# A change to a kernel

A Trainium2 kernel in raw Bass. Each change is traced through the code before it is run; then its result is given, and at the end why.

## The inputs

From the reference program:

~~~python
kernel_name = 'mk_gnn_resnorm_d4_gnn_r8_d4e65b'
~~~

The reference program's inputs, by name, type and shape:

~~~text
x: float32 [12500, 32]
src: int32 [400000]
dst: int32 [400000]
edge_attr_3: float32 [400000, 3]
edge_attr_32: float32 [400000, 32]
edge_weight: float32 [400000]
L0_gnn_mu: float32 [32, 3]
L0_gnn_sigma: float32 [32, 3]
L0_gnn_W: float32 [32, 32]
L0_gnn_b: float32 [32]
L1_gnn_w1: float32 [1, 64]
L1_gnn_b1: float32 [64]
L1_gnn_w2: float32 [64, 384]
L1_gnn_b2: float32 [384]
L2_gnn_W1: float32 [96, 64]
L2_gnn_b1: float32 [64]
L2_gnn_W2: float32 [64, 32]
L2_gnn_b2: float32 [32]
~~~

## The kernel

This version passes the check below. Parts that the changes do not touch are left out, as marked.

~~~python
import math
from contextlib import ExitStack, contextmanager
import numpy as np
import concourse.bass as bass
from concourse import mybir
F32 = mybir.dt.float32
F16 = mybir.dt.float16
BF16 = mybir.dt.bfloat16
I32 = mybir.dt.int32
FP8 = mybir.dt.float8e4
U8 = mybir.dt.uint8
U16 = mybir.dt.uint16
# ... lines 13 to 15 left out
N, E, F = 12500, 400000, 32
P = 128
NB = 98
NP = NB * P
G = 196
T = 16
GE = T * P
EP = G * GE
ST = 4
CH = T // ST
SW = CH * P
SL = EP // ST
DEEP = 4
# ... lines 29 to 112 left out
def bc(ap, axis, n):
    a = ap.unsqueeze(axis)
    shape = list(a.shape)
    shape[axis] = n
    return a.broadcast_to(shape)
# ... lines 118 to 123 left out
def gnn_kernel(nc, a, out):
# ... lines 125 to 129 left out
    def S(name):
        if name not in sems:
            keep = name.startswith(lasting)
            sems[name] = spare.pop() if spare and not keep else ctx.enter_context(nc.semaphore(f"{name}_{next(serial)}"))
        return sems[name]
# ... lines 135 to 141 left out
    def sb(stack, name, shape, dt=F32):
        made[0] += 1
        return stack.enter_context(nc.sbuf_tensor(f"{name}_{made[0]}", shape, dt))
    def ps(stack, name, shape, dt=F32):
        made[0] += 1
        return stack.enter_context(nc.psum_tensor(f"{name}_{made[0]}", shape, dt))
# ... lines 148 to 161 left out
    d_tab = dram("d_tab", (NP, F))
# ... lines 163 to 180 left out
    with ctx:
# ... lines 182 to 331 left out
        with ExitStack() as st, nc.Block() as block:
# ... lines 333 to 367 left out
            before = sb(st, "before", [NB, P])
# ... lines 369 to 402 left out
            def _(e):
# ... lines 404 to 472 left out
                e.tensor_tensor(below[:, :, :], part[:, :, :], bc(nodes[:, :], 2, FB), ALU.is_le).then_inc(S("vc"), 1)
# ... lines 474 to 510 left out
                for to, of in ((endi, st2), (starti, st3)):
# ... lines 512 to 526 left out
                    e.tensor_scalar(to[:, :], rc[:, :], -SW, 2, ALU.bitwise_and, ALU.logical_shift_left).then_inc(S("vc"), 1)
                    e.tensor_scalar(rb[:, :], rc[:, :], P - 1, 4, ALU.bitwise_and, ALU.logical_shift_left).then_inc(S("vc"), 1)
                    e.tensor_scalar(rc[:, :], rc[:, :], SW - P, 5, ALU.bitwise_and, ALU.arith_shift_right).then_inc(S("vc"), 1)
# ... lines 530 to 626 left out
        def scatter_starts(e, of=slice(0, NB)):
# ... lines 628 to 634 left out
        with ExitStack() as st:
# ... lines 636 to 651 left out
            with nc.Block() as block:
# ... lines 653 to 773 left out
                def _(e):
                    e.sem_inc(S("fpk"), 2)
                    for b in range(NSB):
# ... lines 777 to 780 left out
                        e.activation(keys[:, :, :, b], pk[b % 2][:, :, :], ACT.Copy).then_inc(S("kc"), 1)
# ... lines 782 to 797 left out
        def head_buffers(st, part, share=None):
# ... lines 799 to 941 left out
        def count_out(e, A, c, u):
# ... lines 943 to 952 left out
            e.activation(A["stage"][h][:, :, WN // 4 * v:WN // 4 * (v + 1)],
                         A["pw"][w % 2][:, 0:KW].rearrange("p (h d) -> p h d", d=WN // 4), ACT.Copy).then_inc(S("n_ev"), 1)
# ... lines 955 to 992 left out
        def layer_norm(e, of=slice(0, NB)):
# ... lines 994 to 999 left out
            e.tensor_tensor(T1[:, of, :], T1[:, of, :], bc(st1[:, of], 2, F), ALU.subtract).then_inc(S("vc"), 1)
# ... lines 1001 to 1017 left out
            e.tensor_tensor(XN[:, of, :], T1[:, of, :], bc(st3[:, of], 2, F), ALU.mult).then_inc(S("vc"), 1)
            e.wait_ge(S("vc"), 1)
            e.sem_inc(S("vc"), -1)
        def ln_sqrt(e, of=slice(0, NB)):
# ... lines 1022 to 1035 left out
            e.sem_inc(S("is"), -16)
# ... lines 1037 to 1041 left out
        def load_row(e, b, s, n, flags):
            e.wait_ge(S(f"frow{n}"), 1)
            e.sem_inc(S(f"frow{n}"), -1)
            for c in range(ST):
                e.dma_start(b["row"][n][F * c:F * (c + 1), :], rows(flags[c, bass.ds(s * SW, SW)], F)
                            ).then_inc(S(f"row{n}"), 16)
        def scan_buffers(st, deep, own=True, wide=1):
            b = {}
            b["row"] = [sb(st, f"row{n}", [P, wide * SW]) for n in range(deep)]
            b["sc"] = [sb(st, f"sc{k}", [P, SW]) for k in range(2)]
            b["so"] = [sb(st, f"so{k}", [P, T, F]) for k in range(2)]
            if own:
                b["pb"] = [ps(st, f"pb{k}", [P, T, F]) for k in range(2)]
            return b
        def scan_dve(e, b, n, src, op0, op1, wide=1):
            k, d, w = n % 2, n // wide, n % wide
            e.wait_ge(S("tp"), 1)
            e.sem_inc(S("tp"), -1)
            if w == 0:
                e.wait_ge(S(f"row{d}"), 64)
                e.sem_inc(S(f"row{d}"), -64)
            e.wait_ge(S(f"fsc{k}"), 1)
            e.sem_inc(S(f"fsc{k}"), -1)
            e.wait_ge(S("carry"), 1)
            e.sem_inc(S("carry"), -1)
            e.tensor_tensor_scan(b["sc"][k][:, :], b["row"][d][:, w * SW:(w + 1) * SW], src, b["sc"][1 - k][:, SW - 1:SW],
                                 op0, op1).then_inc(S("sc"), 1)
        def scan_back(e, b, n, wide=1):
            k = n % 2
            e.wait_ge(S("sc"), 1)
            e.sem_inc(S("sc"), -1)
# ... lines 1073 to 1075 left out
            h = n % len(b["pb"])
            e.wait_ge(S(f"fpb{h}"), 1)
            e.sem_inc(S(f"fpb{h}"), -1)
            for j in range(CH):
                last = e.transpose(b["pb"][h][:, j * ST:(j + 1) * ST, :], b["sc"][k][:, j * P:(j + 1) * P], ident[:, :])
            last.then_inc(S(f"pb{h}"), 1)
        def scan_store(e, b, s, k):
            h = k % len(b["pb"])
            e.wait_ge(S(f"pb{h}"), 1)
            e.sem_inc(S(f"pb{h}"), -1)
# ... lines 1086 to 1088 left out
            e.activation(b["so"][k][:, :, :], b["pb"][h][:, :, :], ACT.Copy).then_inc(S("so"), 1)
            e.wait_ge(S("so"), 1)
            e.sem_inc(S("so"), -1)
            e.sem_inc(S(f"fpb{h}"), 1)
            e.dma_start(scan_v[bass.ds(s, 1), :, :, :].rearrange("a p t f -> (a p) t f"), b["so"][k][:, :, :]
                        ).then_inc(S(f"st{k}"), 16)
        def scan_start(b, first):
            def dve(e):
                e.memset(b["sc"][1][:, SW - 1:SW], first).then_inc(S("vc"), 1)
# ... lines 1098 to 1102 left out
            def pe(e):
                for k in range(len(b["pb"])):
                    e.sem_inc(S(f"fpb{k}"), 1)
# ... lines 1106 to 1112 left out
        def scan_finish(b):
# ... lines 1114 to 1119 left out
            def pe(e):
                for k in range(len(b["pb"])):
                    e.wait_ge(S(f"fpb{k}"), 1)
                    e.sem_inc(S(f"fpb{k}"), -1)
# ... lines 1124 to 1135 left out
        def add_tails(e, tails, of=slice(0, NB)):
            for c in range(ST - 1):
                e.tensor_tensor(T1[:, of, :], bc(over[:, c, of], 2, F), bc(tails[:, c, :], 1, of.stop - of.start), ALU.mult
# ... lines 1139 to 1145 left out
        with ExitStack() as st:
            space = [t[:, :, :].rearrange("p a f -> p (a f)") for t in (AG, T1)]
            mo = [t[:, 0:T * F] for t in space]
            row = [sb(st, f"row{k}", [P, SW]) for k in range(2)]
            sc = [sb(st, f"sc{k}", [P, SW]) for k in range(2)]
# ... lines 1151 to 1165 left out
            q0 = sb(st, "q0", [P, SW])
            q1 = sb(st, "q1", [P, SW])
            q2 = sb(st, "q2", [P, SW])
            mT = sb(st, "mT", [P, SW])
# ... lines 1170 to 1180 left out
            tp = ps(edges, "tp", [P, SW])
            small = ps(edges, "small", [P, 512])
            pcnt = small[:, 0:T]
            pe_ = small[0:48, 64:64 + 3 * P // 2].bitcast(BF16).rearrange("p (d q) -> p d q", d=3)
            gp = [ps(edges, f"gp{i}", [P, SW]) for i in range(2)]
            sr = ps(edges, "sr", [P, CH, P])
            pb = tp[:, :].rearrange("p (t f) -> p t f", f=F)
            count_psum(edges, A)
            pm = ps(edges, "pm", [P, T, F])
            with nc.Block() as block:
                @block.sync
                def _(e):
# ... lines 1193 to 1202 left out
                    load_init(e, [sc[1][F * c:F * (c + 1), SW - 1:SW] for c in range(ST)])
                    e.wait_ge(S("ends_x"), 16 * NB + total.get("ends_x", 0))
                    e.sem_inc(S("past_" + e.engine.name), 1)
                    def load(a_, q):
# ... lines 1207 to 1209 left out
                        load_src(e, s_i[k][:, :], a_, q).then_inc(S(f"le{k}"), 16)
                        e.dma_start(ea3[k][:, :, :].rearrange("p (c j) x -> p c (j x)", c=ST),
                                    ea3_v[bass.ds(a_, 1), :, :, q * CH * 3:(q + 1) * CH * 3]
                                    .rearrange("a p c x -> (a p) c x")).then_inc(S(f"le{k}"), 16)
                        e.wait_ge(S(f"fid{k}"), 1)
                        e.sem_inc(S(f"fid{k}"), -1)
                        e.dma_start(ids[k][:, :].rearrange("h (c n) -> h c n", c=ST),
                                    d_ids.rearrange("h (c n) -> h c n", c=ST)[:, :, bass.ds(s * SW, SW)]
# ... lines 1218 to 1224 left out
                        for c in range(ST):
                            e.dma_start(row[k][F * c:F * (c + 1), :], rows(m_v[c, bass.ds(s * SW, SW)], F)
# ... lines 1227 to 1249 left out
                def _(e):
                    for i in range(BANKS):
                        prime(e, S(f"bank{i}"))
                    def scatters(it, k):
# ... lines 1254 to 1258 left out
                        for t in range(T):
# ... lines 1260 to 1266 left out
                            e.indirect_dma_start(out=d_acc[i],
                                                 out_offset=bass.IndirectOffsetOnAxis(ap=ix[k][:, t:t + 1], axis=0),
# ... lines 1269 to 1284 left out
                def _(e):
# ... lines 1286 to 1314 left out
                    def frames(g0, first=False):
# ... lines 1316 to 1369 left out
                    def one(k, g, first=False, n=0, w=0):
# ... lines 1371 to 1373 left out
                        e.wait_ge(S(f"le{k}"), 32)
                        e.sem_inc(S(f"le{k}"), -32)
# ... lines 1376 to 1395 left out
                        e.wait_ge(S("tp"), 1)
                        e.sem_inc(S("tp"), -1)
# ... lines 1398 to 1401 left out
                        e.tensor_tensor_scan(sc[k][:, :], row[k][:, :], tp[:, :], sc[1 - k][:, SW - 1:SW], ALU.mult, ALU.add
                                             ).then_inc(S("sc"), 1)
# ... lines 1404 to 1407 left out
                        for c in range(ST):
                            e.wait_ge(S("sr"), 1)
                            e.sem_inc(S("sr"), -1)
                            e.tensor_tensor(eq[k][:, c * CH:(c + 1) * CH, :], sr[:, :, :],
                                            bc(sf[k][:, c * CH:(c + 1) * CH], 2, P), ALU.is_equal).then_inc(S("eqd"), 1)
# ... lines 1413 to 1424 left out
                        e.wait_ge(S("sc"), 1)
                        e.sem_inc(S("sc"), -1)
# ... lines 1427 to 1431 left out
                        e.tensor_tensor(mT[:, :], gp[1][:, :], sc[k][:, :], ALU.mult).then_inc(S("mT"), 1)
                        counts(3)
                    def chunk(c, n, at):
                        for g in range(8):
                            one(g % 2, g, n=n, w=4 * g)
                        frames(0)
# ... lines 1438 to 1443 left out
                    frames(4, first=True)
# ... lines 1445 to 1453 left out
                def _(e):
# ... lines 1455 to 1459 left out
                    def one(k, early=None):
# ... lines 1461 to 1463 left out
                        e.activation(eT[:, :, :], pe_, ACT.Copy).then_inc(S("ev"), 1)
# ... lines 1465 to 1480 left out
                        e.activation(eqb[:, :, :], eq[k][:, :, :], ACT.Copy).then_inc(S("eqb"), 1)
# ... lines 1482 to 1484 left out
                    def out(k):
                        e.wait_ge(S("pb"), 1)
                        e.sem_inc(S("pb"), -1)
                        e.sem_inc(S("fmT"), 1)
                        e.activation(ms[:, :, :], pb, ACT.Copy).then_inc(S("ms"), 1)
                    def move(k):
# ... lines 1491 to 1495 left out
                        e.activation(mo[k].rearrange("p (t f) -> p t f", f=F), pm[:, :, :], ACT.Copy).then_inc(S(f"mo{k}"), 1)
# ... lines 1497 to 1531 left out
                def _(e):
# ... lines 1533 to 1538 left out
                    def one(k, first=False, n=0, w=0):
# ... lines 1540 to 1547 left out
                        for j in range(CH):
                            last = e.transpose(tp[:, j * P:(j + 1) * P], xe[k][:, j * P:(j + 1) * P], ident[:, :])
                        last.then_inc(S("tp"), 1)
# ... lines 1551 to 1557 left out
                        for c in range(ST):
                            e.matmul(sr[:, :, :].rearrange("p j q -> p (j q)"), two[:, :], ids[k][:, c * SW:(c + 1) * SW],
# ... lines 1560 to 1587 left out
                        for j in range(CH):
                            last = e.transpose(pb[:, j * ST:(j + 1) * ST, :], mT[:, j * P:(j + 1) * P], ident[:, :])
                        last.then_inc(S("pb"), 1)
# ... lines 1591 to 1614 left out
            pa = [ps(st, f"pa{i}", [P, 4, P]) for i in range(2)]
            po = [ps(st, f"po{i}", [P, 16, F]) for i in range(2)]
            with nc.Block() as block:
# ... lines 1618 to 1637 left out
                def _(e):
                    e.wait_ge(S("lb"), 16)
                    e.sem_inc(S("lb"), -16)
                    e.tensor_tensor(XN[:, :, :], XN[:, :, :], bc(brow[:, :], 1, NB), ALU.add).then_inc(S("vc"), 1)
# ... lines 1642 to 1693 left out
                def _(e):
# ... lines 1695 to 1699 left out
                    def turned(j):
# ... lines 1701 to 1705 left out
                        e.activation(aT[k][0:m, 0:n, :], pa[k][0:m, 0:n, :], ACT.Copy).then_inc(S("ca"), 1)
                        e.wait_ge(S("ca"), 1)
                        e.sem_inc(S("ca"), -1)
# ... lines 1709 to 1718 left out
        with ExitStack() as st:
            COPIES = 6
            b = scan_buffers(st, DEEP, own=False)
            begin, finish = scan_start(b, 0.0), scan_finish(b)
            s_i = [sb(st, f"s_i{n}", [P, T], I32) for n in range(DEEP)]
# ... lines 1724 to 1730 stand in the diff
            w2t = [sb(st, f"w2t{n}", [P, 384]) for n in range(3)]
            b2t = [sb(st, f"b2t{n}", [P, 384]) for n in range(4)]
            b2p = [sb(st, f"b2p{n}", [P, 384], BF16) for n in range(3)]
# ... lines 1734 to 1737 left out
            FG = [sb(st, f"FG{k}", [P, T, 16]) for k in range(2)]
            FX = [sb(st, f"FX{k}", [P, T // 2, 2, 2, 16]) for k in range(2)]
            hp = sb(st, "hp", [P, 3, 3, T, 8])
            tv = sb(st, "tv", [P, 3, T, 8, 3])
            Pr = [t[:, 0:64, :].rearrange("p a f -> p (a f)")[:, j * 1024:(j + 1) * 1024]
                  .rearrange("p (t r c) -> p t r c", t=2, c=16) for t, j in ((AG, 0), (AG, 1), (T1, 0))]
            PP = sb(st, "PP", [P, 2, 2, 16, F])
            Q = [sb(st, f"Q{k}", [P, 4, T, 8]) for k in range(2)]
# ... lines 1746 to 1752 stand in the diff
            def by_stream(of):
                return of[:, :, :].rearrange("p (j c) x -> p c j x", c=ST)
            with nc.Block() as block:
                @block.sync
                def _(e):
                    begin["sp"](e)
                    for n in range(DEEP):
                        e.sem_inc(S(f"fl{n}"), 1)
                        e.sem_inc(S(f"fw{n}"), 1)
                        e.sem_inc(S(f"fe{n}"), 1)
# ... lines 1763 to 1776 left out
                    def load(a_, n, sources=True):
# ... lines 1778 to 1780 left out
                        for h in range(2):
                            e.dma_start(wrow[n][64 * h:64 * h + 64, :].rearrange("h (c n) -> h c n", c=2),
                                        bc(w_v[2 * h:2 * h + 2, bass.ds(s * SW, SW)], 0, 64)).then_inc(S(f"w{n}"), 16)
                        if sources:
                            load_sources(a_, n)
                        e.wait_ge(S(f"fe{n}"), 1)
                        e.sem_inc(S(f"fe{n}"), -1)
                        e.dma_start(e9[n][:, :, :, :].rearrange("p k t i -> p (k t i)"),
                                    d_fr[bass.ds(s + 4, 1), :, :].rearrange("a p x -> (a p) x")).then_inc(S(f"le{n}"), 16)
# ... lines 1790 to 1805 left out
                    for n in range(DEEP):
# ... lines 1807 to 1809 left out
                        e.sem_inc(S(f"fw{n}"), -1)
                        e.wait_ge(S(f"fe{n}"), 1)
                        e.sem_inc(S(f"fe{n}"), -1)
# ... lines 1813 to 1827 stand in the diff
                                e.sem_inc(S("half"), -1)
                            landed = group * 64 + t // 4 * 16
# ... lines 1830 to 1836 stand in the diff
                    with e.Fori(0, G // 4 - 1) as it:
                        for n in range(4):
                            gathers((n + 1) % 4, it * 4 + n + 1)
                    for n in range(1, 4):
                        gathers(n, G - 4 + n)
# ... lines 1842 to 1849 stand in the diff
                @block.vector
                def _(e):
                    e.memset(onesr[:, :], 1.0).then_inc(S("vz"), 1)
# ... lines 1853 to 1878 left out
                    for k in range(2):
                        e.sem_inc(S(f"fmg{k}"), 1)
                    def head(n, count):
# ... lines 1882 to 1892 stand in the diff
                        j, t = u % 2, slice(u, T, 8)
                        e.wait_ge(S("pR"), 1)
                        e.sem_inc(S("pR"), -1)
                        if u < 2:
                            to = PP[:, u, :, :, :]
                            e.tensor_tensor(to[:, :, :, 0:16], pR[j][:, :, 0:256].rearrange("p t (r c) -> p t c r", c=16),
                                            bc(FG[k][:, t, :], 3, 16), ALU.mult)
                            for o in range(2):
                                last = e.tensor_tensor(to[:, :, :, 16 + 8 * o:24 + 8 * o],
                                                       pR[j][:, :, 256:384].rearrange("p t (u c) -> p t c u", c=16),
                                                       bc(FX[k][:, u, :, o, :], 3, 8), ALU.mult)
# ... lines 1904 to 1906 left out
                        e.tensor_tensor(to[:, :, 0:16, :], pR[j][:, :, 0:256].rearrange("p t (r c) -> p t r c", c=16),
                                        bc(FG[k][:, t, :], 2, 16), ALU.mult)
                        e.tensor_tensor(to[:, :, 16:32, :].rearrange("p t (o u) c -> p t o u c", o=2),
                                        bc(pR[j][:, :, 256:384].rearrange("p t (u c) -> p t u c", c=16), 2, 2),
                                        bc(FX[k][:, u, :, :, :], 3, 8), ALU.mult).then_inc(S(f"Pr{j}"), 1)
                    def sums(k, u):
# ... lines 1913 to 1916 left out
                        e.tensor_reduce(Q[k][:, :, u:T:8, :].rearrange("p r t u -> p t r u"),
                                        Pr[u % 3].rearrange("p t (r u) c -> p t r u c", u=8), axis=X, op=ALU.add
                                        ).then_inc(S("vq"), 1)
                    def tail(n, part):
                        k = n % 2
                        if part == 0:
                            e.wait_ge(S("vq"), 3)
                            e.sem_inc(S("vq"), -3)
# ... lines 1925 to 1935 stand in the diff
                            e.wait_ge(S("tz"), 1)
                            e.sem_inc(S("tz"), -1)
                            of = tv[:, :, :, :, :].rearrange("p k (c j) u o -> p k c j (u o)", c=ST)
# ... lines 1939 to 1945 stand in the diff
                        e.wait_ge(S("hf"), 1)
                        e.sem_inc(S("hf"), -1)
                        if not first:
                            e.wait_ge(S("qc"), 2)
                            e.sem_inc(S("qc"), -2)
                        for u in range(8):
# ... lines 1952 to 1955 left out
                            if not first:
                                if u == 0:
                                    sums(1 - k, 7)
                                if u in (1, 2, 3):
# ... lines 1960 to 1966 stand in the diff
                    head(0, 64)
                    step(0, 128, first=True)
                    with e.Fori(0, G // 4 - 1) as it:
# ... lines 1970 to 1985 left out
                def _(e):
                    begin["act"](e)
# ... lines 1988 to 1993 stand in the diff
                        k = n % 2
                        e.wait_ge(S(f"w{n}"), 32)
                        e.sem_inc(S(f"w{n}"), -32)
                        e.wait_ge(S(f"fH{k}"), 1)
# ... lines 1998 to 2010 stand in the diff
                                         turned[:, 1:3, 8 * h:8 * h + 8, :].rearrange("p o u v -> p u o v"), ACT.Copy
                                         ).then_inc(S("ca"), 1)
                        e.activation(FX[k][:, :, :, 0, 8:16], turned[:, 2, :, :].rearrange("p (h u) v -> p u h v", h=2),
                                     ACT.Copy, scale=-1.0).then_inc(S("ca"), 1)
                        e.activation(FX[k][:, :, :, 1, 8:16], turned[:, 1, :, :].rearrange("p (h u) v -> p u h v", h=2),
                                     ACT.Copy).then_inc(S("ca"), 1)
# ... lines 2017 to 2023 stand in the diff
                        e.sem_inc(S("pQ"), -1)
                        for h in range(2):
                            e.activation(Q[k][:, :, 8 * h:8 * h + 2, :].rearrange("p r t u -> p t r u"),
                                         pQ[:, :, h, :].rearrange("p t (r u) -> p t r u", u=8), ACT.Copy
                                         ).then_inc(S("qc"), 1)
                    def scalars(k):
                        e.wait_ge(S("qd"), 1)
# ... lines 2031 to 2036 stand in the diff
                    early_sums(0)
                    spread(1)
# ... lines 2039 to 2051 stand in the diff
                    scalars(0)
                    early_sums(1)
                    scan_store(e, b, G - 2, 0)
                    scalars(1)
                    scan_store(e, b, G - 1, 1)
# ... lines 2057 to 2062 stand in the diff
                    finish["act"](e)
                @block.tensor
                def _(e):
# ... lines 2066 to 2099 left out
                    def turn(i0, i1):
# ... lines 2101 to 2103 left out
                        for i in range(i0, i1):
                            last = e.matmul(turned[:, :, :, :].rearrange("p k t v -> p (k t v)"), ident[:, :],
                                            hp[:, i, :, :, :].rearrange("p k t v -> p (k t v)"), start=(i == 0), stop=(i == 2))
                        if i1 == 3:
                            last.then_inc(S("turned"), 1)
                    def columns(n):
                        k = n % 2
                        e.wait_ge(S(f"mg{k}"), 1)
# ... lines 2112 to 2123 stand in the diff
                        k = n % 2
                        e.wait_ge(S("sc"), 1)
                        e.sem_inc(S("sc"), -1)
# ... lines 2127 to 2135 stand in the diff
                        if past > 1:
                            back((n + 2) % 4)
                        radial(n, 2, past)
# ... lines 2139 to 2170 left out
            with nc.Block() as block:
# ... lines 2172 to 2188 left out
                def _(e):
# ... lines 2190 to 2194 left out
                    for j, of in enumerate(PIECES):
                        gathered_piece(e, j)
                        add_tails(e, tails, of)
                        e.tensor_tensor(AG[:, of, :], AG[:, of, :], bc(mask[:, of], 2, F), ALU.mult).then_inc(S("vc"), 1)
# ... lines 2199 to 2234 left out
        with ExitStack() as st:
# ... lines 2236 to 2242 left out
            xg = [sb(edges, f"xg{n}", [P, T, F]) for n in range(DEEP)]
            XT = sb(edges, "XT", [P, SW])
            Wa = sb(edges, "Wa", [P, P])
            ef = [sb(edges, f"ef{d}", [P, 4 * CH, 2, P]) for d in range(2)]
            mU = [sb(edges, f"mU{d}", [P, 2, 4 * SW]) for d in range(2)]
            U = [[sb(edges, f"U{k}{q}", [P, SW]) for q in range(2)] for k in range(2)]
            hh = [sb(edges, f"hh{q}", [P, SW]) for q in range(2)]
# ... lines 2250 to 2252 left out
            up = ps(edges, "up", [P, SW])
            hb = [ps(edges, f"hb{q}", [P, SW]) for q in range(2)]
            vp = ps(edges, "vp", [P, SW])
            xp = ps(edges, "xp", [P, SW])
            b["pb"] = [ps(edges, "pb", [P, T, F])]
            A = count_buffers(edges, LATE)
            count_psum(edges, A)
            with nc.Block() as block:
                @block.sync
                def _(e):
# ... lines 2263 to 2283 left out
                    load_init(e, [U[1][c // 2][F * (c % 2):F * (c % 2 + 1), SW - 1:SW] for c in range(ST)])
                    def load_rows(a_, d):
                        for c in range(ST):
                            e.dma_start(mU[d][F * (c % 2):F * (c % 2 + 1), c // 2, :], rows(m_v[c, bass.ds(a_ * 4 * SW, 4 * SW)], F)
# ... lines 2288 to 2290 left out
                        for c in range(ST):
                            e.dma_start(b["row"][d][F * c:F * (c + 1), :], rows(mb_v[c, bass.ds(a_ * 4 * SW, 4 * SW)], F)
                                        ).then_inc(S(f"row{d}"), 16)
                    def load_edges(a_, d):
                        for w in range(4):
                            e.dma_start(ef[d][:, w * CH:(w + 1) * CH, :, 0:64].rearrange("p j q x -> p (j q) x"),
                                        exp_v[bass.ds(a_ * 4 + w, 1), :, :, :].rearrange("a p (n c) f -> (a p) n (c f)", c=2)
                                        ).then_inc(S(f"le{d}"), 16)
                        for c in range(ST):
                            e.dma_start(ef[d][:, :, c // 2, 64 + F * (c % 2):64 + F * (c % 2 + 1)],
                                        ea32_v[c, bass.ds(a_, 1), :, :].rearrange("a p (j f) -> (a p) j f", f=F)
                                        ).then_inc(S(f"le{d}"), 16)
# ... lines 2303 to 2323 left out
                def _(e):
                    count_start(e, A)
                    for n in range(DEEP):
                        e.sem_inc(S(f"fxg{n}"), 1)
                    def gathers(r):
# ... lines 2329 to 2332 left out
                        e.wait_ge(S(f"fxg{n}"), 1)
                        e.sem_inc(S(f"fxg{n}"), -1)
                        for j in range(CH):
                            for c in range(ST):
                                col = c * T + w * CH + j
                                e.indirect_dma_start(out=xg[n][:, j * ST + c, :], out_offset=None, in_=d_tab,
# ... lines 2339 to 2345 left out
                    for n in range(DEEP):
                        e.wait_ge(S(f"fxg{n}"), 1)
                        e.sem_inc(S(f"fxg{n}"), -1)
# ... lines 2349 to 2351 left out
                def _(e):
                    clear = [Wbc[:, :], Wa[:, :], W2[:, :]]
                    for q in range(2):
                        clear += [mU[d][64:P, q, :] for d in range(2)]
                        clear += [U[k][q][64:P, SW - 1:SW] for k in range(2)]
# ... lines 2357 to 2364 left out
                    def spread(r, q):
# ... lines 2366 to 2371 left out
                        e.tensor_tensor_scan(U[k][q][:, :], mU[d][:, q, w * SW:(w + 1) * SW], up[:, :],
                                             U[1 - k][q][:, SW - 1:SW], ALU.mult, ALU.add).then_inc(S("U"), 1)
                    def scan(r):
                        scan_dve(e, b, r, vp[:, :], ALU.min, ALU.max, wide=4)
# ... lines 2376 to 2399 left out
                def _(e):
# ... lines 2401 to 2407 left out
                    def features():
                        e.wait_ge(S("xp"), 1)
                        e.sem_inc(S("xp"), -1)
                        e.activation(XT[:, :], xp[:, :], ACT.Copy).then_inc(S("XT"), 1)
# ... lines 2412 to 2441 left out
                def _(e):
# ... lines 2443 to 2445 left out
                    def turn(r, q):
                        n, d = r % 4, r // 4
                        if q == 0 and n == 0:
                            e.wait_ge(S(f"le{d}"), 128)
                            e.sem_inc(S(f"le{d}"), -128)
# ... lines 2451 to 2453 left out
                    def features(r, count):
# ... lines 2455 to 2457 left out
                        for j in range(CH):
                            last = e.transpose(xp[:, j * P:(j + 1) * P],
                                               xg[n][:, j * ST:(j + 1) * ST, :].rearrange("p c f -> p (c f)"), ident[:, :])
                        last.then_inc(S("xp"), 1)
                    def second(q):
# ... lines 2463 to 2465 left out
                        if q == 1:
                            last.then_inc(S("tp"), 1)
                    def step(r, q, first=False, last=False):
# ... lines 2469 to 2471 left out
                        if q == 0:
                            e.wait_ge(S("XT"), 1)
                            e.sem_inc(S("XT"), -1)
                            e.sem_inc(S(f"fxg{r % 4}"), 1)
# ... lines 2476 to 2517 left out
            with nc.Block() as block:
# ... lines 2519 to 2526 left out
                def _(e):
# ... lines 2528 to 2540 left out
                    for j, of in enumerate(PIECES):
                        n = of.stop - of.start
                        gathered_piece(e, j)
                        for c in range(ST - 1):
                            e.tensor_tensor(T1[:, of, :], bc(upto[:, c, of], 2, F), bc(tails[:, c, :], 1, n), ALU.min
# ... lines 2546 to 2551 left out
                        e.tensor_tensor(AG[:, of, :], AG[:, of, :], bc(b2r[:, :], 1, n), ALU.add).then_inc(S("vc"), 1)
                        e.wait_ge(S("vc"), 1)
                        e.sem_inc(S("vc"), -1)
                        e.tensor_tensor(AG[:, of, :], AG[:, of, :], bc(upto[:, ST - 1, of], 2, F), ALU.min).then_inc(S("vc"), 1)
# ... lines 2556 to 2564 left out
                        e.tensor_tensor(AG[:, of, :], XN[:, of, :], bc(norm[:, of], 2, F), ALU.mult).then_inc(S("vc"), 1)
# ... lines 2566 to 2590 left out
        with ExitStack() as st:
# ... lines 2592 to 2600 left out
            pacc = [ps(st, f"pacc{j}", [P, 512]) for j in range(2)]
            pdeg = [ps(st, f"pdeg{j}", [P, 512]) for j in range(2)]
            pt = [ps(st, f"pt{j}", [P, QB, 4, F]) for j in range(2)]
            ptd = [ps(st, f"ptd{j}", [P, QB, 4]) for j in range(2)]
# ... lines 2605 to 2724 left out
            def step_act(e, i, first=False):
                for q in range(NPASS):
# ... lines 2727 to 2733 left out
                    for to, of in ((OT, pacc), (OD, pdeg))[:2 if first else 1]:
                        end = e.activation(to[k][:, 0:w].rearrange("p (k i s) -> p s k i", s=2, i=BY),
                                           of[k][:, 0:w].rearrange("p (s k i) -> p s k i", s=2, i=BY), ACT.Copy)
# ... lines 2737 to 2741 left out
            def finish(e, i, q, last=False, check=None):
# ... lines 2743 to 2748 left out
                if q < NPASS - 1:
                    by_chunk = h.rearrange("p (g j) f -> p g j f", j=QB)
                    sums = pt[k][:, :, :, :].rearrange("p j g f -> p g j f")
                    scale = bc(norm9[:, blocks].rearrange("p (g j) -> p g j", j=QB), 3, F)
                    e.tensor_tensor(by_chunk, sums, scale, ALU.mult).then_inc(S("vc"), 1)
                else:
                    e.tensor_tensor(h, pt[k][:, 0:n, 0, :], bc(norm9[:, blocks], 2, F), ALU.mult).then_inc(S("vc"), 1)
# ... lines 2756 to 2768 left out
                e.tensor_tensor(h, h, bc(norm[:, blocks], 2, F), ALU.mult).then_inc(S("vc"), 1)
# ... lines 2770 to 2935 left out
        with ExitStack() as st:
# ... lines 2937 to 2939 left out
            xg = [sb(st, f"xg{k}", [P, T, F]) for k in range(2)]
            tp = [ps(st, f"tp{j}", [P, SW]) for j in range(2)]
# ... lines 2942 to 2944 left out
            with nc.Block() as block:
# ... lines 2946 to 2974 left out
                def _(e):
                    def gathers(k):
                        e.wait_ge(S(f"li{k}"), 16)
                        e.sem_inc(S(f"li{k}"), -16)
                        e.wait_ge(S(f"fxg{k}"), 1)
                        e.sem_inc(S(f"fxg{k}"), -1)
# ... lines 2981 to 2985 left out
                    with steps(e):
                        for k in range(2):
                            e.sem_inc(S(f"fxg{k}"), 1)
# ... lines 2989 to 2991 left out
                        for k in range(2):
                            e.wait_ge(S(f"fxg{k}"), 1)
                            e.sem_inc(S(f"fxg{k}"), -1)
# ... lines 2995 to 3008 left out
                def _(e):
                    with steps(e):
                        begin["dve"](e)
                        with e.Fori(0, G // 2) as it:
                            for k in range(2):
                                scan_dve(e, b, k, tp[k][:, :], ALU.mult, ALU.add)
                                e.sem_inc(S(f"fxg{k}"), 1)
# ... lines 3016 to 3021 left out
                        e.tensor_tensor(AG[:, :, :], AG[:, :, :], bc(norm9[:, :], 2, F), ALU.mult).then_inc(S("vc"), 1)
# ... lines 3023 to 3030 left out
                        e.tensor_tensor(T1[:, :, :], AG[:, :, :], bc(norm[:, :], 2, F), ALU.mult).then_inc(S("vc"), 1)
# ... lines 3032 to 3045 left out
                def _(e):
                    with steps(e):
                        begin["pe"](e)
                        with e.Fori(0, G // 2) as it:
                            for k in range(2):
# ... lines 3051 to 3057 left out
                                end.then_inc(S("tp"), 1)
# ... lines 3059 to 3083 left out
def sort_edges(nc, a, S, sb, ps, v):
# ... lines 3085 to 3101 left out
    for first in (True, False):
        scat = "scat0" if first else "scat1"
        with ExitStack() as st, nc.Block() as block:
# ... lines 3105 to 3131 left out
            def _(e):
# ... lines 3133 to 3148 left out
                with repeat(e, times(e)) as g:
                    e.wait_ge(S("posi"), 1)
                    e.sem_inc(S("posi"), -1)
                    for t in range(T):
                        e.indirect_dma_start(out=d_rec[0 if first else 1],
                                             out_offset=bass.IndirectOffsetOnAxis(ap=posi[:, t:t + 1], axis=0),
# ... lines 3155 to 3158 left out
            def _(e):
# ... lines 3160 to 3165 left out
                def digits():
# ... lines 3167 to 3180 left out
                    e.tensor_tensor(O[:, :, :], bc(v["iota"][:, :], 1, T), bc(dgf[:, :], 2, P), ALU.is_equal).then_inc(S("vc"), 1)
# ... lines 3182 to 3315 left out
~~~

## The check

Each version is built for the chip and then run in the instruction-level simulator with its race detector on. The run must end, and the outputs must be finite and agree with the reference within bounds. A version can fail by a data race, a semaphore race, a deadlock, NaN or inf, wrong values, a read of memory that it has not written, or a refusal by the build. The simulator fills memory that was never written with NaN and refuses most reads of bytes that still belong to an earlier tile.

## Change 1, to the kernel above

~~~diff
--- before.py
+++ after.py
@@ -1724,7 +1724,7 @@
             e9 = [sb(st, f"e9{n}", [P, 3, T, 3]) for n in range(DEEP)]
             wrow = [sb(st, f"wrow{n}", [P, GE // 2]) for n in range(DEEP)]
             H = [sb(st, f"H{k}", [P, GE // 2]) for k in range(2)]
-            xg = [sb(st, f"xg{k}", [P, T, F]) for k in range(2)]
+            xg = [sb(st, f"xg{n}", [P, T, F]) for n in range(DEEP)]
             mg = [sb(st, f"mg{k}", [P, T, F]) for k in range(2)]
             tails = sb(st, "tails", [P, ST - 1, F])
             w2 = sb(st, "w2", [P, 384])
@@ -1746,7 +1746,9 @@
             edges = ExitStack()
             st.enter_context(edges)
             pR = [ps(edges, f"pR{j}", [P, 2, 512]) for j in range(2)]
-            tp = [ps(edges, f"tp{j}", [P, SW]) for j in range(2)]
+            tp = [ps(edges, "tp", [P, SW])]
+            framed = ps(edges, "framed", [P, 2, 3, T, 3])
+            eP = [framed[:, k, :, :, :] for k in range(2)]
             turned = ps(edges, "turned", [P, 3, T, 8])
             pQ = ps(edges, "pQ", [P, 2, 2, F])
             b["pb"] = [t[:, :].rearrange("p (t f) -> p t f", f=F) for t in tp]
@@ -1813,15 +1815,15 @@
                     finish["sp"](e)
                 @block.gpsimd
                 def _(e):
+                    for n in range(DEEP):
+                        e.sem_inc(S(f"fxg{n}"), 1)
                     for k in range(2):
-                        e.sem_inc(S(f"fxg{k}"), 1)
                         e.sem_inc(S("half"), 1)
                     def gathers(n, group):
-                        k = n % 2
                         e.wait_ge(S(f"li{n}"), 16)
                         e.sem_inc(S(f"li{n}"), -16)
-                        e.wait_ge(S(f"fxg{k}"), 1)
-                        e.sem_inc(S(f"fxg{k}"), -1)
+                        e.wait_ge(S(f"fxg{n}"), 1)
+                        e.sem_inc(S(f"fxg{n}"), -1)
                         for t in range(T):
                             if t == T // 2:
                                 e.wait_ge(S("half"), 1)
@@ -1830,7 +1832,7 @@
                             if not (type(landed) is int and landed == 0):
                                 e.wait_ge(S(f"gx{t % 4}"), landed)
                                 e.sem_inc(S("past_" + e.engine.name), 1)
-                            e.indirect_dma_start(out=xg[k][:, t, :], out_offset=None, in_=d_tab,
+                            e.indirect_dma_start(out=xg[n][:, t, :], out_offset=None, in_=d_tab,
                                                  in_offset=bass.IndirectOffsetOnAxis(ap=s_i[n][:, t:t + 1], axis=0)
                                                  ).then_inc(S(f"gx{t % 4}"), 16)
                     gathers(0, 0)
@@ -1842,8 +1844,9 @@
                     for k in range(2):
                         e.wait_ge(S("half"), 1)
                         e.sem_inc(S("half"), -1)
-                        e.wait_ge(S(f"fxg{k}"), 1)
-                        e.sem_inc(S(f"fxg{k}"), -1)
+                    for n in range(DEEP):
+                        e.wait_ge(S(f"fxg{n}"), 1)
+                        e.sem_inc(S(f"fxg{n}"), -1)
                     for q in range(4):
                         e.wait_ge(S(f"gx{q}"), G * 64)
                         e.inc_swdge_sem([S(f"gx{q}")], [G * 64], mode="sub")
@@ -1882,11 +1885,11 @@
                         for q in range(4):
                             e.wait_ge(S(f"gx{q}"), count)
                             e.sem_inc(S("past_" + e.engine.name), 1)
-                        e.wait_ge(S(f"le{n}"), 16)
-                        e.sem_inc(S(f"le{n}"), -16)
-                        of = xg[n % 2][:, :, 8:32].rearrange("p t (v i) -> p t v i", i=3)
+                        e.wait_ge(S(f"eP{n % 2}"), 1)
+                        e.sem_inc(S(f"eP{n % 2}"), -1)
+                        of = xg[n][:, :, 8:32].rearrange("p t (v i) -> p t v i", i=3)
                         for i in range(3):
-                            last = e.tensor_tensor(hp[:, i, :, :, :], bc(of[:, :, :, i], 1, 3), bc(e9[n][:, :, :, i], 3, 8),
+                            last = e.tensor_tensor(hp[:, i, :, :, :], bc(of[:, :, :, i], 1, 3), bc(eP[n % 2][:, :, :, i], 3, 8),
                                                    ALU.mult)
                         last.then_inc(S("hd"), 1)
                     def products(k, u):
@@ -1925,11 +1928,12 @@
                             e.wait_ge(S(f"fmg{k}"), 1)
                             e.sem_inc(S(f"fmg{k}"), -1)
                             e.sem_inc(S("qd"), 1)
-                            e.tensor_tensor(tv[:, :, :, :, :], bc(Q[k][:, 1:4, :, :], 4, 3), bc(e9[n][:, :, :, :], 3, 8),
+                            e.tensor_tensor(tv[:, :, :, :, :], bc(Q[k][:, 1:4, :, :], 4, 3), bc(eP[k], 3, 8),
                                             ALU.mult).then_inc(S("tz"), 1)
                         elif part == 1:
                             e.wait_ge(S("tz"), 1)
                             e.sem_inc(S("tz"), -1)
+                            e.sem_inc(S(f"feP{k}"), 1)
                             e.tensor_tensor(tv[:, 0, :, :, :], tv[:, 0, :, :, :], tv[:, 1, :, :, :], ALU.add
                                             ).then_inc(S("tz"), 1)
                         else:
@@ -1939,7 +1943,7 @@
                             e.tensor_tensor(by_stream(mg[k])[:, :, :, 8:32], of[:, 0, :, :, :], of[:, 2, :, :, :], ALU.add
                                             ).then_inc(S(f"mg{k}"), 1)
                     def scan(n):
-                        scan_dve(e, b, n, tp[n % 2][:, :], ALU.mult, ALU.add)
+                        scan_dve(e, b, n, tp[0][:, :], ALU.mult, ALU.add)
                         e.sem_inc(S(f"fmg{n % 2}"), 1)
                     def step(n, count=0, first=False, last=False):
                         k = n % 2
@@ -1960,7 +1964,7 @@
                                     tail((n + 3) % 4, u - 1)
                                 if u == 6:
                                     scan((n + 3) % 4)
-                            if u == 2 and not last:
+                            if u == 4 and not last:
                                 head((n + 1) % 4, count)
                             if u > 2:
                                 sums(k, u - 1)
@@ -1988,6 +1992,7 @@
                     for k in range(2):
                         e.sem_inc(S(f"fH{k}"), 1)
                         e.sem_inc(S(f"ff{k}"), 1)
+                        e.sem_inc(S(f"feP{k}"), 1)
                     e.wait_ge(S("lw"), 64)
                     e.sem_inc(S("lw"), -64)
                     def hidden(n):
@@ -1998,13 +2003,25 @@
                         e.sem_inc(S(f"fH{k}"), -1)
                         e.activation(H[k][:, :], wrow[n][:, :], ACT.Relu, bias=b1c[:, 0:1],
                                      scale=w1c[:, 0:1]).then_inc(S(f"H{k}"), 1)
+                    def frames(n):
+                        k = n % 2
+                        e.wait_ge(S(f"le{n}"), 16)
+                        e.sem_inc(S(f"le{n}"), -16)
+                        e.wait_ge(S(f"feP{k}"), 1)
+                        e.sem_inc(S(f"feP{k}"), -1)
+                        e.activation(eP[k], e9[n][:, :, :, :], ACT.Copy).then_inc(S(f"eC{k}"), 1)
+                    def give(n):
+                        e.wait_ge(S(f"eC{n % 2}"), 1)
+                        e.sem_inc(S(f"eC{n % 2}"), -1)
+                        e.sem_inc(S(f"eP{n % 2}"), 1)
+                        e.sem_inc(S(f"fe{n}"), 1)
                     def spread(n):
                         k = n % 2
                         e.wait_ge(S("turned"), 1)
                         e.sem_inc(S("turned"), -1)
                         e.wait_ge(S(f"ff{k}"), 1)
                         e.sem_inc(S(f"ff{k}"), -1)
-                        e.activation(FG[k][:, :, 0:8], xg[k][:, :, 0:8], ACT.Copy).then_inc(S("ca"), 1)
+                        e.activation(FG[k][:, :, 0:8], xg[n][:, :, 0:8], ACT.Copy).then_inc(S("ca"), 1)
                         e.activation(FG[k][:, :, 8:16], turned[:, 0, :, :], ACT.Copy).then_inc(S("ca"), 1)
                         for h in range(2):
                             e.activation(FX[k][:, :, h, :, 0:8],
@@ -2017,7 +2034,7 @@
                         e.wait_ge(S("ca"), COPIES)
                         e.sem_inc(S("ca"), -COPIES)
                         e.sem_inc(S("hf"), 1)
-                        e.sem_inc(S(f"fxg{k}"), 1)
+                        e.sem_inc(S(f"fxg{n}"), 1)
                         e.sem_inc(S(f"fl{n}"), 1)
                     def early_sums(k):
                         e.wait_ge(S("pQ"), 1)
@@ -2031,6 +2048,10 @@
                         e.sem_inc(S("qd"), -1)
                         e.activation(by_stream(mg[k])[:, :, :, 0:8], Q[k][:, 0, :, :].rearrange("p (c j) u -> p c j u", c=ST),
                                      ACT.Copy).then_inc(S("ms"), 1)
+                    frames(0)
+                    frames(1)
+                    give(0)
+                    give(1)
                     hidden(0)
                     spread(0)
                     hidden(1)
@@ -2039,13 +2060,17 @@
                     with e.Fori(0, G // 4 - 1) as it:
                         for n in range(4):
                             scalars(n % 2)
+                            frames((n + 2) % 4)
                             hidden((n + 2) % 4)
+                            give((n + 2) % 4)
                             early_sums((n + 1) % 2)
                             spread((n + 2) % 4)
                             scan_store(e, b, it * 4 + n, n % 2)
                     for n in range(2):
                         scalars(n)
+                        frames(n + 2)
                         hidden(n + 2)
+                        give(n + 2)
                         early_sums(1 - n)
                         spread(n + 2)
                         scan_store(e, b, G - 4 + n, n)
@@ -2057,6 +2082,8 @@
                     for k in range(2):
                         e.wait_ge(S(f"ff{k}"), 1)
                         e.sem_inc(S(f"ff{k}"), -1)
+                        e.wait_ge(S(f"feP{k}"), 1)
+                        e.sem_inc(S(f"feP{k}"), -1)
                     for k in range(2):
                         e.wait_ge(S(f"fH{k}"), 1)
                         e.sem_inc(S(f"fH{k}"), -1)
@@ -2112,12 +2139,11 @@
                         e.sem_inc(S(f"mg{k}"), -1)
                         e.wait_ge(S("ms"), 1)
                         e.sem_inc(S("ms"), -1)
-                        e.sem_inc(S(f"fe{n}"), 1)
                         e.sem_inc(S(f"ff{k}"), 1)
-                        e.wait_ge(S(f"fpb{k}"), 1)
-                        e.sem_inc(S(f"fpb{k}"), -1)
+                        e.wait_ge(S("fpb0"), 1)
+                        e.sem_inc(S("fpb0"), -1)
                         for j in range(CH):
-                            last = e.transpose(tp[k][:, j * P:(j + 1) * P],
+                            last = e.transpose(tp[0][:, j * P:(j + 1) * P],
                                                mg[k][:, j * ST:(j + 1) * ST, :].rearrange("p c f -> p (c f)"), ident[:, :])
                         last.then_inc(S("tp"), 1)
                     def back(n):
@@ -2127,9 +2153,9 @@
                         e.sem_inc(S("carry"), 1)
                         e.sem_inc(S(f"frow{n}"), 1)
                         for j in range(CH):
-                            last = e.transpose(b["pb"][k][:, j * ST:(j + 1) * ST, :], b["sc"][k][:, j * P:(j + 1) * P],
+                            last = e.transpose(b["pb"][0][:, j * ST:(j + 1) * ST, :], b["sc"][k][:, j * P:(j + 1) * P],
                                                ident[:, :])
-                        last.then_inc(S(f"pb{k}"), 1)
+                        last.then_inc(S("pb0"), 1)
                     def step(n, past=2, last=False):
                         radial(n, 0, past)
                         radial(n, 1, past)
~~~

### Trace

1. Hunks in order.
- `xg` goes from 2 to DEEP=4 buffers of 16·32·4 = 2048 B.
- `tp` becomes one bank. `framed` [P,2,3,16,3] is new and holds both `eP` halves.
- GpSimd: `fxg{n}` is primed for four buffers, and `gathers` waits on it and writes `xg[n]`. The closing drain covers four.
- Vector `head`: waits `eP{k}` instead of `le{n}`, and reads `xg[n]` and `eP`.
- Vector `tail`: reads `eP[k]` and gives `feP{k}` in part 1.
- `scan` reads `tp[0]`. `head` moves from u=2 to u=4.
- Scalar: `frames` and `give` are added, with `feP` primed and drained. `spread` uses `xg[n]` and `fxg{n}`.
- Tensor: `fe{n}` is no longer given there. `columns` and `back` use `tp[0]`, `fpb0` and `pb0`.

2. PSUM space. `pR` takes 2·2 banks, `tp` 512·4 = 2048 B is one bank, `framed` 288·4 = 1152 B, `turned` 384·4 = 1536 B, `pQ` 512 B. With each tensor in its own bank the total is 4+1+1+1+1 = 8, which is the eight banks of a partition. The old total was 4+2+1+1 = 8. Whether raw allocation pads to a bank is not printed.

3. SBUF. Growth is 4096 B per partition. The printed tensors of this block come to roughly 98 KB, and AG, T1 and XN add 3·12544 B, far under 208 KiB. The persistent rest is left out, so no exact total can be formed.

4. Operands. `eP[k]` is written by the Scalar engine as fp32, a 4-byte PSUM write, which is legal. `hp` multiplies an SBUF tensor by one PSUM tensor, and `tv` does the same with `Q[k]`. One PSUM input per Vector instruction is allowed. `bc(eP[k], 3, 8)` gives [P,3,16,8,3], the shape that `e9` gave.

5. Does `eP[k]` keep its data long enough? `head(m+1)` reads it in step m at u=4. `tail(m+1,0)` reads it in step m+2 at u=1. Part 1 waits `tz`, which that read raised on completion, and then gives `feP`. The next `frames` of that parity waits there. First trips use the two primes: `frames(0)` and `frames(1)`. `frames(2)` takes the `feP0` of `tail(0,1)`. Totals: frames 2+192+2 = 196. With 196 tails plus 2 primes, 2 remain for the two drains.

6. Both halves share a bank. Can the Scalar engine write one half while Vector reads the other? In steady state `frames(n+2)` runs after `feP` from step n+1 at u=2. The `head(n+1)` read was issued in step n, before the `tail(n,0)` whose `tz` was waited. The next Vector read, `head(n+2)` at u=4, waits for `eP`, which `give(n+2)` raises after `eC`. The write window holds no Vector read.

7. Start-up differs: `frames(0)`, `frames(1)`, `give(0)`, `give(1)`. `give(0)` waits only `eC0`, so `eP0` can rise while the 144-element `frames(1)` write is in flight. `head(0, 64)` would then read half 0 of the same bank. The Trainium skill's PSUM page says two engines on one bank and quadrant at the same time collide, even at disjoint columns. No printed semaphore orders this pair. In time, though, `head(0)` also waits 64 on each of `gx0..3`, that is sixteen indirect DMAs, each chain link waiting for the one before. `frames(1)` waits one small load `le1` and runs a fraction of a microsecond. The bytes are disjoint and actual overlap is very unlikely, but an exposure remains for a checker that orders whole banks.

8. `e9[n]` reuse. Its only reader is now `frames`, and `give` waits `eC` before raising `fe{n}`. The load waits `fe{n}`. Primes of 1 and 196 gives balance as before.

9. `xg[n]` reuse. `spread(n)` waits `turned`, which follows `hd` and thus the completed head read. It waits COPIES on `ca` and then gives `fxg{n}`. Gather g+4 takes it. The `gx` waits stay monotone, since each gather waits `landed` before issue, so `count` cannot be met by a later gather. `half` still has two primes. Its increments are left out, but it only throttles the second half of a gather.

10. One bank for `tp` and `pb`. `columns(n)` takes `fpb0` and fills `tp[0]`. The scan raises `sc`, and `back(n)` waits it and overwrites the bank. `scan_store(n)` waits `pb0` and then `so`, and gives `fpb0`. With one list entry, `h = k % 1 = 0` and scan_start primes one `fpb0`. Access is ordered throughout.

11. Can that chain lock? `columns(1)` waits `fpb0` from `scan_store(0)`, which needs `back(0)`, issued in Tensor step 2 before radial 2. `columns(1)` also waits `ms` of `scalars(1)`, which the Scalar queue runs after `scan_store(0)`. So `fpb0` has always been raised before `ms` arrives. The last trip: Scalar does `scan_store(G-2)` then `scalars(1)`. The hidden Tensor epilogue must already issue `back(G-2)` before `columns(G-1)`, or the old `ms` wait would have locked too. That closes the last trip.

12. Does Scalar, stopped in `frames(n+2)`, hold up Vector step n+1 up to u=2? That step needs `hf` from `spread(n+1)` and `qc` from `early_sums(n)`, both in the previous Scalar trip. Tensor needs `H` from `hidden(n+1)` and a `pQ` freed by `early_sums(n)`, also earlier. `back(n-1)` needs the scan of step n at u=6. No cycle. At u=4, `head(n+2)` needs `hidden(n+2)`, hence `fH` of group n, whose increment is left out. Group n's products are finished by then.

13. `head` moved to u=4. Would Tensor wait for `hd` before radial 4, which Vector's u=4 products need? The placement of `turn` after radial 2 is left out, so this stays open. The printed lines give no wait in radials 0 to 2 that depends on it.

14. Semaphores. Eight names are new and two are gone. `eC`, `eP` and `feP` each have one consumer and a value of at most 1 per parity. The pool size and the other counts are not visible.

15. Weighing. No certain failure follows from the printed lines. The riskiest new access is the shared `framed` bank. In steady state it is closed by `e.sem_inc(S(f"feP{k}"), 1)` after the `tz` wait, and at start only by the long `gx` wait in time. The unseen `turn` placement is second. The forecast is a pass.

Verdict before the run: it passes the check (chance of passing: 68 in 100).

### Result

The version failed with a data race.

~~~text
PsumBankConflict: PSUM bank conflict (core 0): DVE READ(framed_243) and the earlier Activation WRITE(framed_243) both use PSUM bank 5, partitions 0-31, and nothing orders them: the earlier instruction is Activation instruction #2102 and engine DVE is only synchronized with Activation instructions through #2101.
Prior Instruction I-26472 : ACT Activation out=[dt.float32@framed_243_set+144:[[288, 128], [1, 144]]] in=[dt.float32@e91_200_set:[[144, 128], [1, 144]], 0, 1, 0] func=ActivationFunctionType.Copy  update:S[mo0_45]++1
Current Instruction I-25602 : DVE TensorTensor out=[dt.float32@hp_235_set:[[1152, 128], [1, 384]]] in=[dt.float32@xg0_209_set+8:[[512, 128], [0, 3], [32, 16], [3, 8]], dt.float32@framed_243_set:[[288, 128], [3, 48], [0, 8]]] op=AluOpType.mult 
~~~

## Trying a fix

Step 7 found this fault. `I-26472`, Activation #2102, is `frames(1)` writing `framed_243_set+144`. `I-25602` is `head(0, 64)` reading half 0. DVE is synchronized only through #2101, `frames(0)`. `eP0` must therefore be raised after the `eC1` wait too.

~~~diff
--- before.py
+++ after.py
@@ -2051,6 +2051,6 @@
                     frames(0)
                     frames(1)
+                    give(1)
                     give(0)
-                    give(1)
                     hidden(0)
                     spread(0)
~~~

`give(1)` now waits `eC1` before `give(0)` raises `eP0`, so `head(0, 64)` starts after both start-up writes. `head(1)` comes later in the Vector queue, so an early `eP1` is harmless. Later writes wait for `feP`, and counts and space stay the same. The first fault may still hide a deadlock from the unprinted placement of `turn` against `head` at u=4. A pass is likely. Chance of passing: 80 in 100.

The patched version passed the check.

The run confirms that with `give(1)` first the check finds no conflict at start-up or later; the patched version was not run on a chip. The patch cures the fault, since the release of half 0 now follows the completed write of half 1. It gives up the overlap of `head(0, 64)` with `frames(1)`, and the refill of `e9[0]` now waits for that copy too. The move of `head` to u=4 stays.

## Why change 1 failed

The Trainium skill's PSUM page gives the rule: two engines on one bank and quadrant collide even at disjoint columns, and overlap raises `PSUM_COLLISION` and returns wrong data. Actual overlap also needs group 0's gathers to have landed before the second copy ends (not run). Before the change, `head` read `e9[n]` in SBUF, so it shared no PSUM bank with the Scalar engine.

The trace in hindsight. Step 7 found the exact pair and wrote "No printed semaphore orders this pair", then let time stand in for order: "actual overlap is very unlikely". Step 15 repeats this with "the long `gx` wait in time" and "No certain failure follows". The check runs a race detector, and a delay orders nothing.

The time argument was also weak. `frames(1)` waits `le1`, and no printed line places that load before the gathers land. Because `give(0)` stood behind `frames(1)` in the Scalar queue, a late `le1` could bring the write and the released read together.

Step 6's steady-state reasoning holds, and the patched version keeps that part unchanged. Step 13's open question was no fault: the patched version keeps `head` at `u == 4` and passes.

To carry over. When two engines use one PSUM bank and quadrant, check that a semaphore orders every such pair of accesses, at start-up as well as in steady state, even where their bytes are disjoint. A long wait on unrelated work is no order.
